# A change to a kernel

A Trainium2 kernel in raw Bass. Each change is traced through the code before it is run; then its result is given, and at the end why.

## The inputs

From the reference program:

~~~python
kernel_name = 'mk_hybrid_d1_jaxref_r8_5056f5'
~~~

The reference program's inputs, by name, type and shape:

~~~text
L0_attn_a_x: float32 [1, 2048, 128]
L0_attn_a_Wq: float32 [256, 128]
L0_attn_a_Wkv_down: float32 [64, 128]
L0_attn_a_Wk_up: float32 [256, 64]
L0_attn_a_Wv_up: float32 [256, 64]
L0_attn_a_Wo: float32 [128, 256]
L0_attn_b_w_qkv: float32 [128, 384]
L0_attn_b_b_qkv: float32 [384]
L0_attn_b_w_out: float32 [128, 128]
L0_attn_b_b_out: float32 [128]
L0_ffn_gate_w: float32 [128, 8]
L0_ffn_base_wgu: float32 [128, 704]
L0_ffn_base_wd: float32 [352, 128]
L0_ffn_exp_wgu: float32 [8, 128, 704]
L0_ffn_exp_wd: float32 [8, 352, 128]
~~~

## The kernel

This version passes the check below. Parts that the changes do not touch are left out, as marked.

~~~python
import numpy as np
import concourse.bass as bass
from concourse import mybir
from contextlib import ExitStack
F32 = mybir.dt.float32
F32R = mybir.dt.float32r
U32 = mybir.dt.uint32
ALU = mybir.AluOpType
ACT = mybir.ActivationFunctionType
AX = mybir.AxisListType
P = 128
T, D = 2048, 128
NT = T // P
QC = 512
NC = T // QC
TPC = QC // P
G = 4
HA, DA, RANK = 8, 32, 64
HB, DB = 16, 8
GA, GB = HA // G, HB // G
E, I = 8, 352
FT = [(0, 128), (128, 128), (256, 96)]
EPS = 1e-5
MASKED = -1e38
SA = 32
CA = 3 * SA
KA_ROWS = CA + 2
CB = 3 * DB
BANKS = 3
RING = {"A": [3, 4, 5], "B": [3, 4, 5, 7]}
VALUES, ONES = 6, 7
START_TURN_BANK = 7
TAIL_OUT, TAIL_TURN = 7, 5
START_BANKS = [0, 1, 2, 7]
SLOTS = 18
C_ID, C_COL = 0, 128
COLS = ["lo_qa", "lo_ka", "lo_lat", "neg_ka", "lo_qb", "lo_kb", "neg_kb", "zero"]
C_IOTA = C_COL + len(COLS)
C_ALL = C_IOTA + E
def constants():
    c = np.zeros((P, C_ALL), np.float32)
    r = np.arange(P)
    c[:, C_ID:C_ID + P] = np.eye(P)
    cols = {
        "lo_qa": (r // SA == 1),
        "lo_ka": (r // SA == 2),
        "lo_lat": (r >= RANK),
        "neg_ka": -1.0 * ((r == CA) | (r == CA + 1)),
        "lo_qb": (r % 32 // DB == 1),
        "lo_kb": (r % 32 // DB == 2),
        "neg_kb": -1.0 * ((r % 32 == CB) | (r % 32 == CB + 1)),
        "zero": 0 * r,
    }
    for i, n in enumerate(COLS):
        c[:, C_COL + i] = cols[n]
    c[:, C_IOTA:C_IOTA + E] = np.arange(E)[None, :]
    return c
def diagonal_masks():
    r = np.arange(P)
    return np.stack([np.where(r[None, :] > r[:, None], MASKED, 0),
                     np.where(r[None, :] < r[:, None], MASKED, 0)], axis=1).astype(np.float32)
class Order:
    EAGER = 0.0
    BEHIND = 2
    LAG = 0.25
    def __init__(self, kind):
        self.kind = kind
        self.a = kind == "A"
        self.groups = GA if self.a else GB
        if self.a:
            self.steps = [(g, c) for g in range(GA) for c in range(NC)]
        else:
            self.steps = [(g, c) for g in range(GB) for c in (range(NC) if g % 2 else reversed(range(NC)))]
        self.ahead = 1 if self.a else 3
        self.events, self.at, self.uses = [], {}, 0
        self.use_at = []
        self.freed_at, self.freed_by = {}, {"vector": 0, "activation": 0}
        self.tiles, self.tile_at, self.projections = 0, {}, 0
        self.key_count, self.key_at = 0, {}
        self.proj_at, self.last_tile_of_group, self.last_key_of_group = {}, {}, {}
        self.tensor, self.vector, self.activation = 0.0, 0.0, 0.0
        self.freed, self.ready, self.exp_done = [], {}, []
        self.build()
    def key_tiles(self, n):
        g, c = self.steps[n]
        if self.a:
            return [(k, QC, False) for k in range(NT)]
        ks = [(c * TPC + d, (d + 1) * P, True) for d in reversed(range(TPC))]
        return ks + [(k, QC, False) for k in range((c + 1) * TPC, NT)]
    def first_key_chunk(self, n):
        return 0 if self.a else self.steps[n][1]
    def width(self, n, q, k):
        return QC - P * q if not self.a and k == self.first_key_chunk(n) else QC
    def adder(self, n, k, h):
        if not self.a or k % 2 == 0:
            return None
        return "vector" if n == len(self.steps) - 1 and h >= G // 2 else "pool"
    def costs(self, use):
        kind = use[0]
        if kind == "max":
            w = self.width(use[1], *use[3:])
            return 0.0004 * w + (0.06 if w < QC or not self.a else 0), 0.06 + w / 960
        return {"q": (0.65, 0.7), "k": (0.45 if self.a else 0.65, 0.7), "lat": (0.65, 0.7), "v": (0.4, 0.6),
                "shift": (0.3, 0.65), "out": (0.9, 0.65), "turn": (0.3, 0.65)}[kind]
    def freer(self, use):
        return "activation" if self.a and use[0] in ("v", "shift") else "vector"
    def ring(self, *use):
        bank_free = self.freed[self.uses - len(RING[self.kind])] if self.uses >= len(RING[self.kind]) else 0
        pe, dve = self.costs(use)
        self.tensor = max(self.tensor, bank_free, self.when(use)) + pe
        who, done = self.freer(use), self.tensor
        if who == "activation" or use[0] in ("q", "k", "lat", "turn"):
            self.activation = done = max(self.activation, done + self.LAG) + 0.5
        if who == "vector":
            self.vector = done = max(self.vector, done + self.LAG) + dve
        self.freed.append(done + self.LAG)
        self.ready[use] = done + self.LAG
        self.use_at.append(use)
        self.freed_at[use] = self.freed_by[who]
        self.freed_by[who] += 1
        if use[0] == "max" and use[3] == TPC - 1 and use[4] == NC - 1:
            self.vector += 0.4
            self.ready["parts", use[1], use[2]] = self.vector + 3 * self.LAG
        self.at[use] = self.uses
        self.uses += 1
        if use[0] in ("q", "k", "lat"):
            self.proj_at[use] = self.projections
            self.projections += 1
        self.events.append(("ring", use))
    def for_group(self, g):
        heads = range(G) if self.a else [0]
        return [("k", g, h, c) for c in range(NC) for h in heads] + [("v", g, c) for c in range(NC)]
    def for_queries(self, n):
        kcs = range(self.first_key_chunk(n), NC)
        out = [("q", n, h) for h in (range(G) if self.a else [0])]
        for h in range(G):
            out += [("max", n, h, q, k) for q in range(TPC) for k in kcs]
            if self.a or h == G - 1:
                out.append(("shift", n, h if self.a else 0))
        return out
    def when(self, use):
        if use[0] == "max":
            _, n, h, _, _ = use
            keys = self.ready.get(("k", self.steps[n][0], G - 1 if self.a else 0, NC - 1), 0)
            return max(self.ready[("q", n, h if self.a else 0)], keys + (0 if self.a else 4))
        if use[0] == "shift":
            return self.ready["parts", use[1], use[2] if self.a else G - 1]
        return 0
    def prepare(self, todo):
        depth = len(RING[self.kind])
        while True:
            start = max(self.tensor, self.exp_done[self.tiles - BANKS] if self.tiles >= BANKS else 0)
            if self.uses >= depth and self.freed[self.uses - depth] > start - self.EAGER:
                return
            use = self.next_of(todo)
            if use is None:
                return
            self.ring(*use)
    def scores(self, n, k, h):
        _, width, diagonal = self.key_tiles(n)[k]
        self.events.append(("scores", n, k, h))
        start = max(self.tensor, self.exp_done[self.tiles - BANKS] if self.tiles >= BANKS else 0)
        self.tensor = start + 0.22 * width / QC + (0.06 if diagonal else 0)
        self.activation = max(self.activation, self.tensor + self.LAG) + 0.06 + width / 1200
        self.exp_done.append(self.activation + self.LAG)
        self.tile_at[n, k, h] = self.tiles
        self.tiles += 1
    def next_of(self, todo, force=False):
        if not todo:
            return None
        if force or self.when(todo[0]) <= self.tensor:
            return todo.pop(0)
        if todo[0][0] == "shift" and len(todo) > 1:
            use = todo[1]
            if (use[0] == "q" or use[0] == "max" and use[3] < TPC - 1) and self.when(use) <= self.tensor:
                return todo.pop(1)
        return None
    def build(self):
        if self.a:
            for c in range(NC):
                self.ring("lat", c)
        first = self.for_group(0)
        if not self.a:
            early = [("k", 0, 0, 0), ("k", 0, 0, 1), ("v", 0, 0), ("v", 0, 1)]
            for use in early:
                self.ring(*use)
                first.remove(use)
            self.events.append(("last_turn",))
        for use in first + self.for_queries(0):
            self.ring(*use)
        last = len(self.steps) - 1
        planned = 0
        todo, late = [], []
        for n, (g, c) in enumerate(self.steps):
            keys = self.key_tiles(n)
            if n % NC == 0 and g + 1 < self.groups:
                todo = self.for_group(g + 1) + todo
            while planned < min(last, n + self.ahead):
                planned += 1
                todo += self.for_queries(planned)
            for u in range(G * len(keys)):
# ... lines 202 to 213 left out
                self.prepare(todo)
            while todo and any(x[0] in ("q", "max", "shift") and x[1] == n + 1 for x in todo):
                self.ring(*(self.next_of(todo) or self.next_of(todo, force=True)))
            late = [(max(0, at - G * len(keys)), ev) for at, ev in late]
            self.last_tile_of_group[g] = self.tiles
            self.last_key_of_group[g] = self.key_count
# ... lines 220 to 248 left out
    def products(self, n, k, h, late, u):
        at = (n, k - 1) if k else (n - 1, len(self.key_tiles(n - 1)) - 1)
        if h == self.BEHIND and at[0] >= 0:
            self.values(at, late, u)
        count = self.key_count - 1
        if self.a and h == 0 and count % 2 == 0 and count >= 4:
            pair = (count - 4) // 2
            self.ones(pair)
            if pair % (NT // 2) == NT // 2 - 1:
                late.append((u + 1, ("weigh", pair // (NT // 2))))
    def values(self, at, late, u):
        self.events.append(("values", *at))
        self.tensor = max(self.tensor, self.exp_done[G * self.key_at[at] + G - 1]) + max(0.15, 1.0 * self.key_tiles(at[0])[at[1]][1] / QC)
        if at[1] == len(self.key_tiles(at[0])) - 1:
            self.events.append(("evacuate", at[0]))
            if not self.a:
                late.append((u + 3, ("weigh", at[0])))
    def ones(self, pair):
        self.events.append(("ones", pair))
        self.tensor += 1.0
def build(nc, x_in, wq_a, wkv_a, wk_a, wv_a, wo_a, wq_b, wk_b, wv_b, bq_b, bk_b, bv_b, wo_b, bo_b,
          gate_w, base_wgu, base_wd, exp_wgu, exp_wd, consts, masks, out):
    orders = {"A": Order("A"), "B": Order("B")}
    ctx = ExitStack()
    with ctx:
        def sb(name, shape, dt=F32):
            return ctx.enter_context(nc.sbuf_tensor(name, shape, dt))
        def sem(name):
            return ctx.enter_context(nc.semaphore(name))
        cst = sb("cst", [P, C_ALL])
        ident = cst[:, C_ID:C_ID + P]
        identr = sb("identr", [P, P], F32R)
        maskr = sb("maskr", [P, 2, P], F32R)
        ones = sb("ones", [P, 32])
        x = sb("x", [P, NT, D])
        xh = sb("xh", [P, T], F32R)
        xl = sb("xl", [P, T], F32R)
        kst = sb("kst", [P, 2, G, T], F32R)
        qst = sb("qst", [P, 2, G, QC], F32R)
        vst = sb("vst", [P, 2, NT, P])
        prob = sb("prob", [P, SLOTS, QC])
        tmp = sb("tmp", [P, 2, QC], F32R)
        flat = sb("flat", [P, T], F32R)
        mx = sb("mx", [P, 2, TPC, NC])
        mq = sb("mq", [P, 2, G, TPC])
        ct = sb("ct", [P, 2, TPC, P], F32R)
        o_sb = sb("o_sb", [P, QC])
        rinv = sb("rinv", [P, QC])
        rc = sb("rc", [P, QC // 32])
        ot = sb("ot", [P, QC])
        spare = prob[:].rearrange("p a n -> p (a n)")
        def in_spare(at, *shape):
            n = int(np.prod(shape))
            names = "abc"[:len(shape)]
            a = spare[:, at:at + n]
            if len(shape) == 1:
                return a
            return a.rearrange(f"p ({' '.join(names)}) -> p {' '.join(names)}", **dict(zip(names, shape)))
        xn = sb("xn", [P, 2, TPC, D])
        stats = sb("stats", [P, NT, 6])
        mv = sb("mv", [P, NT, 2])
        marker = sb("marker", [P, 2])
        ve = sb("ve", [P, NT])
        rs = sb("rs", [P, NT])
        newton = sb("newton", [P, TPC])
        minus_half = sb("minus_half", [P, TPC])
        mask_raw = in_spare(3072, 2, P)
        wq_raw, wqh, wql = in_spare(0, HA, KA_ROWS), sb("wqh", [P, HA, KA_ROWS], F32R), sb("wql", [P, HA, KA_ROWS], F32R)
# ... lines 317 to 326 left out
        bv_sb = sb("bv_sb", [P, D])
        bo_sb = ot[:, P:P + D]
        gw_raw, gwh, gwl = sb("gw_raw", [P, E]), sb("gwh", [P, E], F32R), sb("gwl", [P, E], F32R)
        wgu = vst[:, 0, :, :].rearrange("p t d -> p (t d)")[:, 0:4 * I].rearrange("p (a n) -> p a n", a=2)
        wd = [tmp[:, par, 0:len(FT) * D].bitcast(F32).rearrange("p (f d) -> p f d", d=D) for par in range(2)]
        split_at = [qst[:, par, :, :].rearrange("p h n -> p (h n)") for par in range(2)]
        wguh, wgul = ([a[:, i * 2 * I:(i + 1) * 2 * I] for a in split_at] for i in range(2))
        silu = in_spare(0, 2, QC)
        hid = in_spare(2 * QC, 2, len(FT), QC)
        lg, pr, top, cw2 = (in_spare(8 * QC + i * P, NT, E) for i in range(4))
        lmax = sb("lmax", [P, NT])
        lrecip = sb("lrecip", [P, NT])
        topi = in_spare(16 * QC + P, NT, 8).bitcast(U32)
        topf = sb("topf", [P, NT, 2])
        wtop = sb("wtop", [P, NT, 2])
        cw = sb("cw", [P, NT, E])
        ps = ctx.enter_context(nc.psum_tensor("ps", [P, 8, QC], F32))
        def bank_of(kind, m):
            od = orders[kind]
            for part, bank in ((0, TAIL_OUT), (3, TAIL_TURN)):
                if od.at[od.tail[part][0][1]] == m:
                    return bank
            return RING[kind][m % len(RING[kind])]
        def q_slot(od, n, h):
            return qst[:, n % 2, h if od.a else n // 2 % 2, :]
        Q_STEPS = {"A": 2, "B": 4}
        def col(name, rows=P):
            i = C_COL + COLS.index(name)
            return cst[0:rows, i:i + 1]
        loaded = {n: sem("loaded_" + n) for n in ("cst", "qa", "ca", "ka", "va", "small", "b", "masks")}
        loaded["x"] = [sem(f"loaded_x{c}") for c in range(NC)]
        weights_split = sem("weights_split")
        filled = sem("filled")
        S = {}
        for kind in "AB":
            for n in ("scores_ready", "exp_done", "values_done", "ring_full", "freed_by_vector", "freed_by_activation",
                      "high_ready", "evacuated", "inverted", "weighed", "shift_parts", "keys_ready"):
                S[kind, n] = sem(n + "_" + kind)
        chain = sem("vector_chain")
        pair_summed = {who: sem("pair_summed_by_" + who) for who in ("pool", "vector")}
        ones_done = sem("ones_done")
        var_ready, root_ready = sem("var_ready"), sem("root_ready")
        norm_ready, turned, high_done, parts_done = sem("norm_ready"), sem("turned"), sem("high_done"), sem("parts_done")
        logits_taken = sem("logits_taken")
        logits_ready, logits_shifted, exp_logits = sem("logits_ready"), sem("logits_shifted"), sem("exp_logits")
        gu_loaded = [sem("gu_loaded0"), sem("gu_loaded1")]
        gu_split, gate_ready, up_ready, silu_done, hidden_ready, down_ready, added = (
            sem(n) for n in ("gu_split", "gate_ready", "up_ready", "silu_done", "hidden_ready", "down_ready", "added"))
        stored = sem("stored")
        attention_done, biases_ready, bias_added = sem("attention_done"), sem("biases_ready"), sem("bias_added")
        NEXP = E + 1
        UNITS = NEXP * NC
        def loads_of(r, e):
            return r * (NEXP + 1 - e % 2) // 2 + e // 2 + 1
        SPLITS = ["wc", "wk", "wq", "wv", "gw", "wqb", "wkb", "wvb"]
        def split_count(name):
            return 2 * (SPLITS.index(name) + 1)
        def wait_freed(eng, kind, *use):
            od = orders[kind]
            eng.wait_ge(S[kind, "freed_by_" + od.freer(use)], od.freed_at[use] + 1)
        def wait_all_freed(eng, kind):
            for who, count in orders[kind].freed_before_tail.items():
                if count:
                    eng.wait_ge(S[kind, "freed_by_" + who], count)
        def tail_after(i, f):
            return {(0, 1): 0, (0, 2): 1, (1, 0): 2, (1, 1): 3}.get((i, f))
        def wait_parts(eng, r, c):
            if r % 2 == 0:
                eng.wait_ge(parts_done, NC * (r // 2) + c + 1)
            else:
                kind = "AB"[r // 2]
                wait_freed(eng, kind, "turn", c)
        def add_pair(queue, engine, od, n, k, h):
            key = od.key_at[n, k]
            queue.wait_ge(S["A", "exp_done"], G * key + h + 1)
            queue.wait_ge(S["A", "values_done"], key)
            first, second = prob[:, (G * (key - 1) + h) % SLOTS, :], prob[:, (G * key + h) % SLOTS, :]
            engine.tensor_tensor(first, first, second, ALU.add).then_inc(pair_summed[od.adder(n, k, h)], 1)
        def split_expert(queue, engine, r, e):
            par, n = e % 2, NEXP * r + e
            queue.wait_ge(gu_loaded[par], 48 * loads_of(r, e))
            if n:
                queue.wait_ge(gu_split, 2 * n)
            if e >= 2:
                queue.wait_ge(up_ready, len(FT) * NC * (n - 1))
            else:
                od = orders["AB"[r]]
                tiles = od.tile_at[len(od.steps) - 1, 0, 0] if e == 0 else od.tiles
                queue.wait_ge(S["AB"[r], "scores_ready"], tiles)
            engine.tensor_copy(wguh[par], wgu[:, par, :]).then_inc(gu_split, 1)
            queue.wait_ge(gu_split, 2 * n + 1)
            engine.tensor_tensor(wgul[par], wgu[:, par, :], wguh[par].bitcast(F32), ALU.subtract)\
                .then_inc(gu_split, 1)
        block = ctx.enter_context(nc.Block())
        @block.sync
        def _(sp):
# ... lines 423 to 433 left out
            def load_b():
                for dst, src in ((wqb_raw, wq_b), (wkb_raw, wk_b), (wvb_raw, wv_b), (wo_sb[:], wo_b),
                                 (bias[:, 0, :], bq_b), (bias[:, 1, :], bk_b)):
                    sp.dma_start(dst, src).then_inc(loaded["b"], 16)
                sp.dma_start(bv_sb[:], bv_b.broadcast_to([P, D])).then_inc(loaded["b"], 16)
                sp.dma_start(bo_sb, bo_b.broadcast_to([P, D])).then_inc(loaded["b"], 16)
            def load_expert(r, e, gu, down):
                par, n = e % 2, NEXP * r + e
                if e >= 2:
                    sp.wait_ge(gu_split, 2 * (n - 1))
                    sp.wait_ge(down_ready, NC * (n - 1))
                elif e == 0:
                    od = orders["AB"[r]]
                    last_use = max(od.proj_at, key=od.proj_at.get)
                    wait_freed(sp, "AB"[r], *last_use)
                    sp.wait_ge(S["AB"[r], "values_done"], od.last_key_of_group[od.groups - 2])
                sp.dma_start(wgu[:, par, :], gu).then_inc(gu_loaded[par], 16)
                sp.dma_start(wd[par][:, 0:2, :], down[0:256, :].rearrange("(f p) d -> p f d", p=P)).then_inc(gu_loaded[par], 16)
                sp.dma_start(wd[par][0:96, 2, :], down[256:I, :]).then_inc(gu_loaded[par], 16)
            def load_experts(r):
                load_expert(r, 0, base_wgu, base_wd)
                load_expert(r, 1, exp_wgu[0], exp_wd[0])
                if r == 0:
                    sp.wait_ge(attention_done, 1)
                    load_b()
                for e in range(1, E):
                    load_expert(r, e + 1, exp_wgu[e], exp_wd[e])
# ... lines 461 to 467 left out
                    sp.wait_ge(S["B", "scores_ready"], od.last_tile_of_group[g - 2])
# ... lines 469 to 478 left out
        def _(pool):
            n_split = [0]
            def split(hi, lo, raw):
                nc.gpsimd.tensor_copy(hi, raw).then_inc(weights_split, 1)
                n_split[0] += 1
                pool.wait_ge(weights_split, n_split[0])
                nc.gpsimd.tensor_tensor(lo, raw, hi.bitcast(F32), ALU.subtract).then_inc(weights_split, 1)
                n_split[0] += 1
            def power(i):
                c = i % NC
                pool.wait_ge(var_ready, i + 1)
                t = slice(c * TPC, (c + 1) * TPC)
                nc.gpsimd.tensor_tensor(rs[:, t], ve[:, t], minus_half[:], ALU.pow).then_inc(root_ready, 1)
            def attention(kind, r, events=None):
                od = orders[kind]
                for ev in events or od.events:
                    if ev[0] == "norm_a":
                        power(NC * r + ev[1])
# ... lines 497 to 506 left out
            nc.gpsimd.memset(ones[:], 1.0).then_inc(filled, 1)
            nc.gpsimd.memset(ct[:].bitcast(F32), 0.0).then_inc(filled, 1)
            pool.wait_ge(filled, 1)
            for c in range(NC):
# ... lines 511 to 524 left out
            pool.wait_ge(attention_done, 1)
            nc.gpsimd.memset(ct[:].bitcast(F32), 0.0).then_inc(filled, 1)
            nc.gpsimd.memset(vst[:, 1, :, :], 1.0).then_inc(filled, 1)
            nc.gpsimd.memset(kst[:].bitcast(F32), 0.0).then_inc(filled, 1)
# ... lines 529 to 547 left out
        def _(act):
            def high_part(i, bank):
                c = i % NC
                nc.scalar.activation(xh[:, c * QC:(c + 1) * QC], ps[:, bank, :], ACT.Identity).then_inc(high_done, 1)
            def attention(kind, r, events=None):
                od = orders[kind]
# ... lines 554 to 608 left out
            def ffn(r):
                def exp_of_logits(c):
                    act.wait_ge(logits_shifted, NC * r + c + 1)
                    t = slice(c * TPC, (c + 1) * TPC)
                    nc.scalar.activation(pr[:, t, :], lg[:, t, :], ACT.Exp).then_inc(exp_logits, 1)
                def turn(c):
                    act.wait_ge(turned, NC * (r + 1) + c + 1)
                    high_part(NC * (2 * r + 2) + c, 7 - c % 2)
# ... lines 617 to 643 left out
        def _(v):
            n_chain = [0]
            def link(ins):
                ins.then_inc(chain, 1)
                n_chain[0] += 1
                v.wait_ge(chain, n_chain[0])
            def norm_a(i):
                c = i % NC
                for t in range(c * TPC, (c + 1) * TPC):
                    last = nc.vector.bn_stats(stats[:, t, :], x[:, t, :])
                link(last)
                for t in range(c * TPC, (c + 1) * TPC):
                    last = nc.vector.bn_aggr(mv[:, t, :], stats[:, t, :])
                link(last)
                t = slice(c * TPC, (c + 1) * TPC)
                nc.vector.tensor_scalar(ve[:, t], mv[:, t, 1], EPS, None, ALU.add).then_inc(var_ready, 1)
            def norm_b(i):
                c = i % NC
                t = slice(c * TPC, (c + 1) * TPC)
                v.wait_ge(root_ready, i + 1)
                link(nc.vector.tensor_tensor(newton[:], rs[:, t], rs[:, t], ALU.mult))
                link(nc.vector.tensor_tensor(newton[:], newton[:], ve[:, t], ALU.mult))
                link(nc.vector.tensor_scalar(newton[:], newton[:], -0.5, 1.5, ALU.mult, ALU.add))
                link(nc.vector.tensor_tensor(rs[:, t], rs[:, t], newton[:], ALU.mult))
                for q in range(TPC):
                    t = c * TPC + q
                    last = nc.vector.tensor_scalar(xn[:, c % 2, q, :], x[:, t, :], mv[:, t, 0:1], rs[:, t:t + 1],
                                                   ALU.subtract, ALU.mult)
                last.then_inc(norm_ready, 1)
            def low_part(i, bank, signal):
                c = i % NC
                v.wait_ge(high_done, i + 1)
                nc.vector.tensor_tensor(xl[:, c * QC:(c + 1) * QC], ps[:, bank, :],
                                        xh[:, c * QC:(c + 1) * QC].bitcast(F32), ALU.subtract).then_inc(signal, 1)
            def attention(kind, r, events=None):
                od = orders[kind]
                full, free = S[kind, "ring_full"], S[kind, "freed_by_vector"]
                for ev in events or od.events:
                    if ev[0] == "last_turn":
# ... lines 683 to 695 left out
                    if ev[0] == "weigh":
# ... lines 697 to 702 left out
                        else:
                            v.wait_ge(S[kind, "evacuated"], n + 1)
                            sums, row = o_sb[:], DB
                        link(nc.vector.transpose(rinv[:], sums))
                        link(nc.vector.reciprocal(rc[:], rinv[:].rearrange("p (b r) -> p b r", r=32)[:, :, row]))
                        nc.vector.transpose(rinv[:], rc[:].rearrange("p (b r) -> p b r", r=1).broadcast_to([P, QC // 32, 32]))\
                            .then_inc(S[kind, "inverted"], 1)
                    if ev[0] == "scale" and ev[1] == len(od.steps) - 1:
                        v.wait_ge(S[kind, "evacuated"], ev[1] + 1)
                        v.wait_ge(S[kind, "inverted"], ev[1] + 1)
                        nc.vector.tensor_tensor(ot[:], o_sb[:], rinv[:], ALU.mult).then_inc(S[kind, "weighed"], 1)
                    if ev[0] != "ring" or od.freer(ev[1]) != "vector":
                        continue
                    use = ev[1]
                    m = od.at[use]
                    bank = bank_of(kind, m)
                    v.wait_ge(full, m + 1)
                    if use in od.proj_at:
# ... lines 721 to 734 left out
                        else:
                            _, n, h = use
                            rows = KA_ROWS if od.a else P
                            add = col("zero", rows) if od.a else bias[:, 0, od.steps[n][0]:od.steps[n][0] + 1]
                            dst = q_slot(od, n, h)[0:rows, :]
                            if n >= Q_STEPS[kind]:
                                v.wait_ge(S[kind, "scores_ready"], od.tile_at[n - Q_STEPS[kind] + 1, 0, 0])
                        nc.vector.scalar_tensor_tensor(dst, ps[0:rows, bank, :], add, tmp[0:rows, j % 2, :].bitcast(F32),
                                                       ALU.add, ALU.subtract).then_inc(free, 1)
                    elif use[0] == "v":
                        _, g, c = use
                        dst = vst[:, g % 2, c * TPC:(c + 1) * TPC, :]
                        if g >= 2 and c == 0:
                            v.wait_ge(S[kind, "values_done"], od.last_key_of_group[g - 2])
                        width = G * DB
                        for q in range(TPC):
                            ins = nc.vector.tensor_tensor(
                                dst[:, q, :].rearrange("p (h r) -> p h r", r=32)[:, :, 0:DB],
                                ps[:, bank, q * width:(q + 1) * width].rearrange("p (h r) -> p h r", r=DB),
                                bv_sb[:, g * width:(g + 1) * width].rearrange("p (h r) -> p h r", r=DB), ALU.add)
                        ins.then_inc(free, 1)
                    elif use[0] == "max":
                        _, n, h, q, k = use
                        first = od.first_key_chunk(n)
                        lo = P * q if (not od.a and k == first) else 0
                        nc.vector.reduce_max(mx[:, h % 2, q, k:k + 1], ps[:, bank, lo:QC], AX.X).then_inc(free, 1)
                        if q == TPC - 1 and k == NC - 1:
                            v.wait_ge(free, od.freed_at[use] + 1)
                            link(nc.vector.reduce_max(mq[:, n % 2, h, :], mx[:, h % 2, :, first:NC], AX.X))
                            par, at = (h % 2, CA) if od.a else (n % 2, 32 * h + CB)
                            before = ("shift", n - 2, 0) if not od.a else ("shift", n, h - 2) if h >= 2 else ("shift", n - 1, h + 2)
                            if before[1] >= 0:
                                v.wait_ge(full, od.at[before] + 1)
                            hi = ct[:, par, :, at:at + 1].rearrange("p t a -> p (t a)")
                            lo_part = ct[:, par, :, at + 1:at + 2].rearrange("p t a -> p (t a)")
                            link(nc.vector.tensor_copy(hi, mq[:, n % 2, h, :]))
                            nc.vector.tensor_tensor(lo_part, mq[:, n % 2, h, :], hi.bitcast(F32), ALU.subtract)\
                                .then_inc(S[kind, "shift_parts"], 1)
                    elif use[0] == "shift":
                        dst = q_slot(od, *use[1:])
                        nc.vector.tensor_tensor(dst, ps[:, bank, :], dst.bitcast(F32), ALU.add).then_inc(free, 1)
                    elif use[0] == "turn":
                        low_part(NC * r + use[1], bank, free)
                    elif use[0] == "out":
                        c = od.steps[use[1]][1]
                        if not od.a and use[1] == 0:
                            v.wait_ge(bias_added, 1)
                        xs = x[:, c * TPC:(c + 1) * TPC, :]
                        nc.vector.tensor_tensor(xs, ps[:, bank, :].rearrange("p (t d) -> p t d", d=P), xs, ALU.add)\
                            .then_inc(free, 1)
                    if ev == ("ring", ("out", len(od.steps) - 1)):
                        wait_freed(v, kind, *use)
                        nc.vector.memset(marker[:, 0:1], 0.0).then_inc(attention_done, 1)
                        v.wait_ge(attention_done, 1 if od.a else 2)
            def b_biases():
                v.wait_ge(loaded["b"], 128)
                v.wait_ge(filled, 4)
                link(nc.vector.tensor_scalar(bias[:, 2, :], bias[:, 0, :], col("lo_qb"), None, ALU.mult))
                nc.vector.tensor_scalar(bias[:, 3, :], bias[:, 1, :], col("lo_kb"), None, ALU.mult).then_inc(biases_ready, 1)
                v.wait_ge(biases_ready, 1)
                link(nc.vector.tensor_scalar(bias[:, 1, :], bias[:, 1, :], col("neg_kb"), None, ALU.add))
            def ffn(r):
                wide = [P, TPC, E]
                def route_a(c):
                    t = slice(c * TPC, (c + 1) * TPC)
                    v.wait_ge(logits_ready, NC * r + c + 1)
                    nc.vector.tensor_copy(lg[:, t, :], ps[:, 6 + c % 2, 0:TPC * E].rearrange("p (t e) -> p t e", e=E))\
                        .then_inc(logits_taken, 1)
                    v.wait_ge(logits_taken, NC * r + c + 1)
                    link(nc.vector.reduce_max(lmax[:, t], lg[:, t, :], AX.X))
                    nc.vector.tensor_tensor(lg[:, t, :], lg[:, t, :], lmax[:, t].rearrange("p (t a) -> p t a", a=1)
                                            .broadcast_to(wide), ALU.subtract).then_inc(logits_shifted, 1)
                def route_b(c):
                    t = slice(c * TPC, (c + 1) * TPC)
                    lsum, lrec = lmax[:, t], lrecip[:, t]
                    def spread(a, n=E):
                        return a.broadcast_to([P, TPC, n])
                    v.wait_ge(exp_logits, NC * r + c + 1)
                    link(nc.vector.reduce_sum(lsum, pr[:, t, :], AX.X))
                    link(nc.vector.reciprocal(lrec, lsum))
                    link(nc.vector.tensor_tensor(pr[:, t, :], pr[:, t, :], spread(lrec.rearrange("p (t a) -> p t a", a=1)),
                                                 ALU.mult))
                    for q in range(c * TPC, (c + 1) * TPC):
                        last = nc.vector.max(top[:, q, :], pr[:, q, :])
                    link(last)
                    for q in range(c * TPC, (c + 1) * TPC):
                        last = nc.vector.max_index(topi[:, q, :], top[:, q, :], pr[:, q, :])
                    link(last)
                    nc.vector.tensor_copy(topf[:, t, :], topi[:, t, 0:2])
                    link(nc.vector.tensor_tensor(lsum, top[:, t, 0], top[:, t, 1], ALU.add))
                    link(nc.vector.reciprocal(lrec, lsum))
                    link(nc.vector.tensor_tensor(wtop[:, t, :], top[:, t, 0:2],
                                                 spread(lrec.rearrange("p (t a) -> p t a", a=1), 2), ALU.mult))
                    iota = cst[:, C_IOTA:C_IOTA + E].rearrange("p (a e) -> p a e", a=1).broadcast_to(wide)
                    for i, dst in enumerate((cw[:, t, :], cw2[:, t, :])):
                        link(nc.vector.tensor_tensor(dst, iota, spread(topf[:, t, i:i + 1]), ALU.is_equal))
                        link(nc.vector.tensor_tensor(dst, dst, spread(wtop[:, t, i:i + 1]), ALU.mult))
                    link(nc.vector.tensor_tensor(cw[:, t, :], cw[:, t, :], cw2[:, t, :], ALU.add))
                def add_down(i):
                    e, c = divmod(i, NC)
# ... lines 835 to 847 left out
                def norm_a_after(c):
                    v.wait_ge(added, UNITS * r + (NEXP - 1) * NC + c + 1)
                    norm_a(2 * NC + c)
                def norm_b_after(c):
                    if c >= 2:
                        v.wait_ge(turned, NC + c - 1)
                    norm_b(2 * NC + c)
# ... lines 855 to 890 left out
            v.wait_ge(loaded["masks"], 16)
            link(nc.vector.tensor_copy(maskr[:], mask_raw))
            for c in range(NC + 2):
                if c < NC:
# ... lines 895 to 907 left out
        def _(pe):
            mm = nc.tensor.matmul
            def turn(i, bank):
                pe.wait_ge(norm_ready, i + 1)
                c = i % NC
                for q in range(TPC):
                    last = nc.tensor.transpose(ps[:, bank, q * P:(q + 1) * P], xn[:, c % 2, q, :], ident)
                return last
            def three(dst, wh, wl, xs, start=True, stop=True):
                a, b = xs
                mm(dst, wh, a, start=start, stop=False)
                mm(dst, wh, b, start=False, stop=False)
                return mm(dst, wl, a, start=False, stop=stop)
            def attention(kind, r, events=None):
# ... lines 922 to 925 left out
                for ev in events or od.events:
# ... lines 927 to 977 left out
                    elif ev[0] == "ring":
                        use = ev[1]
                        m = od.at[use]
                        bank = bank_of(kind, m)
                        if od.a and use in first_uses:
                            pe.wait_ge(weights_split, split_count(first_uses[use]))
                        if m >= depth and not events:
                            wait_freed(pe, kind, *od.use_at[m - depth])
                        if use[0] == "turn":
                            last = turn(NC * r + use[1], bank)
                        elif use[0] == "lat":
                            c = use[1]
                            wait_parts(pe, 0, c)
                            xs = (xh[:, c * QC:(c + 1) * QC], xl[:, c * QC:(c + 1) * QC])
                            last = three(ps[:, bank, :], wch[:], wcl[:], xs)
                        elif use[0] == "k" and od.a:
                            _, g, h, c = use
                            wait_freed(pe, kind, "lat", NC - 1)
                            dst, rhs = ps[0:KA_ROWS, bank, :], flat[:, c * QC:(c + 1) * QC]
                            mm(dst, wkh[:, g * G + h, :], rhs, start=True, stop=False)
                            last = mm(dst, wkl[:, g * G + h, :], rhs, start=False, stop=True)
                        elif use[0] == "v":
                            _, g, c = use
                            for q in range(TPC) if od.a else []:
                                lhs = flat[:, c * QC + q * P:c * QC + (q + 1) * P]
                                dst = ps[:, bank, q * P:(q + 1) * P]
                                mm(dst, lhs, wvh[:, g * P:(g + 1) * P], start=True, stop=False)
                                last = mm(dst, lhs, wvl[:, g * P:(g + 1) * P], start=False, stop=True)
                            for q in [] if od.a else range(TPC):
                                s = slice(c * QC + q * P, c * QC + (q + 1) * P)
                                w = slice(g * G * DB, (g + 1) * G * DB)
                                dst = ps[:, bank, q * G * DB:(q + 1) * G * DB]
                                mm(dst, xh[:, s], wvbh[:, w], start=True, stop=False)
                                mm(dst, xl[:, s], wvbh[:, w], start=False, stop=False)
                                last = mm(dst, xh[:, s], wvbl[:, w], start=False, stop=True)
                        elif use[0] == "k":
                            _, g, _, c = use
                            xs = (xh[:, c * QC:(c + 1) * QC], xl[:, c * QC:(c + 1) * QC])
                            last = three(ps[:, bank, :], wkbh[:, g, :], wkbl[:, g, :], xs)
                        elif use[0] == "q":
                            _, n, h = use
                            g, c = od.steps[n]
                            xs = (xh[:, c * QC:(c + 1) * QC], xl[:, c * QC:(c + 1) * QC])
                            if od.a:
                                last = three(ps[0:KA_ROWS, bank, :], wqh[:, g * G + h, :], wql[:, g * G + h, :], xs)
                            else:
                                last = three(ps[:, bank, :], wqbh[:, g, :], wqbl[:, g, :], xs)
                        elif use[0] == "max":
                            _, n, h, q, k = use
                            g, c = od.steps[n]
                            if q == 0 and k == od.first_key_chunk(n):
                                wait_freed(pe, kind, "q", n, h if od.a else 0)
                                if od.a:
                                    wait_freed(pe, kind, "k", g, G - 1, NC - 1)
                                else:
                                    pe.wait_ge(S[kind, "keys_ready"], 16 * G * (g + 1))
                            rows = CA if od.a else P
                            diagonal = not od.a and k == c
                            lo = P * q if diagonal else 0
                            lhs = q_slot(od, n, h)[0:rows, q * P:(q + 1) * P]
                            last = mm(ps[:, bank, lo:QC], lhs, kst[0:rows, g % 2, h, k * QC + lo:(k + 1) * QC],
                                      start=True, stop=not diagonal)
                            if diagonal:
                                last = mm(ps[:, bank, lo:lo + P], identr[:], maskr[:, 1, :], start=False, stop=True)
                        elif use[0] == "shift":
                            _, n, h = use
                            if od.a:
                                pe.wait_ge(S[kind, "shift_parts"], G * n + h + 1)
                                rows, par = KA_ROWS, h % 2
                            else:
                                pe.wait_ge(S[kind, "shift_parts"], G * (n + 1))
                                rows, par = P, n % 2
                            for q in range(TPC):
                                last = mm(ps[0:rows, bank, q * P:(q + 1) * P], ct[:, par, q, 0:rows], identr[:],
                                          start=True, stop=True)
                        elif use[0] == "out":
                            n = use[1]
                            g, c = od.steps[n]
                            pe.wait_ge(S[kind, "weighed"], n + 1)
                            for q in range(TPC):
                                last = mm(ps[:, bank, q * P:(q + 1) * P], ot[:, q * P:(q + 1) * P],
                                          wo_sb[:, g, :], start=True, stop=True)
                        last.then_inc(full, 1)
            def ffn(r):
                def logits(c):
                    if c == 0 and r == 0:
                        pe.wait_ge(weights_split, split_count("gw"))
                    if c >= 2 or r:
                        pe.wait_ge(logits_taken, NC * r + c - 1)
                    if c == TAIL_OUT - 6:
                        wait_freed(pe, "AB"[r], "out", len(orders["AB"[r]].steps) - 1)
                    for q in range(TPC):
                        s = slice(c * QC + q * P, c * QC + (q + 1) * P)
                        dst = ps[:, 6 + c % 2, q * E:(q + 1) * E]
                        mm(dst, xh[:, s], gwh[:], start=True, stop=False)
# ... lines 1073 to 1076 left out
                def down(i):
                    y = UNITS * r + i
                    pe.wait_ge(hidden_ready, (y + 1) * len(FT))
                    if y >= 2:
                        pe.wait_ge(added, y - 1)
                    if i == TAIL_TURN - 4:
                        wait_freed(pe, "AB"[r], "turn", NC - 1)
                    for q in range(TPC):
                        for f, (_, rows) in enumerate(FT):
                            last = mm(ps[:, 4 + y % 2, q * P:(q + 1) * P], hid[0:rows, y % 2, f, q * P:(q + 1) * P],
                                      wd[i // NC % 2][0:rows, f, :], start=f == 0, stop=f == len(FT) - 1)
                    last.then_inc(down_ready, 1)
                def turn_after(c):
                    if c >= 2:
                        pe.wait_ge(parts_done, NC + c - 1)
                    turn(2 * NC + c, 7 - c % 2).then_inc(turned, 1)
# ... lines 1093 to 1136 left out
def stack_heads(w, heads, width, parts, pitch):
    w = w.reshape(w.shape[0], heads, width)
    zero = np.zeros((w.shape[0], heads, pitch - parts * width), w.dtype)
    return np.concatenate([w] * parts + [zero], axis=2)
def kernel(L0_attn_a_x, L0_attn_a_Wq, L0_attn_a_Wkv_down, L0_attn_a_Wk_up, L0_attn_a_Wv_up, L0_attn_a_Wo,
# ... lines 1142 to 1180 left out
    args = [nc.dram_tensor("in_" + n, a.shape, mybir.dt.from_np(a.dtype), kind="ExternalInput").ap()
            for n, a in arrays.items()]
    out = nc.dram_tensor("out_x", (T, D), F32, kind="ExternalOutput").ap()
# ... lines 1184 to 1187 left out
~~~

## The check

Each version is built for the chip and then run in the instruction-level simulator with its race detector on. The run must end, and the outputs must be finite and agree with the reference within bounds. A version can fail by a data race, a semaphore race, a deadlock, NaN or inf, wrong values, a read of memory that it has not written, or a refusal by the build. The simulator fills memory that was never written with NaN and refuses most reads of bytes that still belong to an earlier tile.

## Change 1, to the kernel above

~~~diff
--- before.py
+++ after.py
@@ -60,7 +60,7 @@
     return np.stack([np.where(r[None, :] > r[:, None], MASKED, 0),
                      np.where(r[None, :] < r[:, None], MASKED, 0)], axis=1).astype(np.float32)
 class Order:
-    EAGER = 0.0
+    EAGER = -0.3
     BEHIND = 2
     LAG = 0.25
     def __init__(self, kind):
~~~

### Trace

1. One hunk: `EAGER = 0.0` becomes `EAGER = -0.3` in `Order`. It is read once among the printed lines, in `prepare`. It adds no operand or buffer. It moves "ring" events against "scores" and "values" events, so it touches PE, Vector and ACT queue order, the ring banks (`"A": [3, 4, 5]`, `"B": [3, 4, 5, 7]`) and the wait counts read from the order.

2. The test is `if self.uses >= depth and self.freed[self.uses - depth] > start - self.EAGER: return`. Formerly a use was placed only when its bank was free by `start`. Now it is placed if the bank frees by `start + 0.3`, so a burst continues while successive banks free at most 0.3 after the tensor clock.

3. Do the counts go stale? `at`, `freed_at`, `use_at`, `tile_at` and `last_key_of_group` are rebuilt from the new order. PE, ACT, Vector and Pool walk `od.events`. Thresholds follow, so the open question is circular waiting.

4. Can a "max" overtake its shift? `next_of` lets one jump only when `use[3] < TPC - 1`, so the `before` shift still precedes the last row. This closes irrespective of EAGER.

5. Query slots, B: the wait is on `od.tile_at[n - Q_STEPS[kind] + 1, 0, 0]`, that is step n-3. `ahead` is 3, so q of n is planned no earlier than step n-3. In the loop `self.prepare(todo)` stands last; lines 202 to 213, presumably holding the `scores` call, are left out. No cycle is seen here.

6. Order A, group keys: 16 k uses precede the v uses. A bank's round trip is 0.45+0.25+0.5+0.25+0.7+0.25 = 2.4 over three banks, 0.8 per use, against 0.45 of PE. The average gap 0.35 exceeds 0.3, so bursts break after about three. Sixteen k's do not fit in two units.

7. Order B, group values: Vector does `if g >= 2 and c == 0: v.wait_ge(S[kind, "values_done"], od.last_key_of_group[g - 2])`. For g = 2 these uses enter `todo` at n = 4 through `todo = self.for_group(g + 1) + todo`. The last key of group 0 gets its values from `products` with `h == self.BEHIND`, at (4, 0, 2). The prepares of u = 0 and u = 1 come before it.

8. Which count would be fatal? Eight uses are k0..k3, v0..v3. A ninth takes v0's bank, and PE runs `wait_freed(pe, kind, *od.use_at[m - depth])` for it. Vector cannot free v0 before `values_done`, which PE reaches only after the ninth use. Can nine fit?

9. Model for n = 4. Vector is the busier engine: about 40 maxes of 0.593 per step against about 40 exps of 0.487. The step end then forces the next step's maxes and shift. With the last shift ending at T, the first score ends at T+0.28. The k's end at 0.93, 1.58, 2.23, 2.88. Their vector ends are 2.63, 3.33, 4.03, 4.73, freed at 2.88, 3.58, 4.28, 4.98.

10. v0 starts at 2.88 and ends at 3.28. v1's bank frees at 3.58, exactly 0.3 later; v2 and v3 repeat 0.7 - 0.4 = 0.3. Under the old value each would return.

11. The tie needs rounding. The clock at n = 4 is past 64, likely 100 to 200. On grid 2^-46, 0.7 and 0.4 + 0.3 round to the same sum. On 2^-45 the right side is one unit larger. Neither satisfies `>`, so the burst goes on: v1 ends 3.98, v2 4.68, v3 5.38.

12. The ninth use: v0's modelled free time is 4.73+0.6+0.25 = 5.58, below 5.68. The model does not contain the `values_done` wait. The head of `todo` is then likely `("q", 5, 0)`, for which `when` returns 0. It is placed before u = 2, which closes the cycle of step 8. The same pattern offers itself at n = 8 for group 3.

13. Can another engine break it? Only PE increments `values_done`; PE executes its list in order and stops at the ninth use. The Trainium skill makes the engines independent streams joined by semaphores, so Vector's wait cannot be passed. Lines 202 to 213 might restrict `prepare`; they are left out.

14. Weighing: no new memory access and no stale count was found. The fault met first is the circular wait in B between q on PE and v0 on Vector. It rests on modelled times and an assumed saturated Vector, so it is probable, not certain. The forecast is a hang.

Verdict before the run: it deadlocks (chance of passing: 27 in 100).

### Result

The version deadlocked.

~~~text
DeadlockException: Deadlock detected!
simulate(): machine quiescent with 17 timeline(s) still parked — deadlock:
  core 0 I-1068: parked on SemWait { wait: SyncWait { sync_type: semaphore, id: 133, ant_name: Some("evacuated_B"), wait_mode: sem_ge_imm, wait_value: Some(4), wait_reg: None }, receive_overhead_ns: 8 }
  core 0 I-134: parked on SemWait { wait: SyncWait { sync_type: semaphore, id: 130, ant_name: Some("freed_by_vector_B"), wait_mode: sem_ge_imm, wait_value: Some(445), wait_reg: None }, receive_overhead_ns: 0 }
  core 0 I-18281: parked on SemWait { wait: SyncWait { sync_type: semaphore, id: 130, ant_name: Some("freed_by_vector_B"), wait_mode: sem_ge_imm, wait_value: Some(341), wait_reg: None }, receive_overhead_ns: 12 }
  core 0 I-3880: parked on SemWait { wait: SyncWait { sync_type: semaphore, id: 129, ant_name: Some("ring_full_B"), wait_mode: sem_ge_imm, wait_value: Some(346), wait_reg: None }, receive_overhead_ns: 4 }
  core 0 I-9358: parked on SemWait { wait: SyncWait { sync_type: semaphore, id: 128, ant_name: Some("values_done_B"), wait_mode: sem_ge_imm, wait_value: Some(40), wait_reg: None }, receive_overhead_ns: 7 }
[cut]
~~~

## Trying a fix

Steps 8 and 13 found it. Vector waits for `values_done_B` 40, the count of group 0, at v0 of group 2. `freed_by_vector_B` 341 is likely PE's ninth-use wait. The repair tried holds v behind those values in `when` and keeps Vector's wait, since `vst` needs it. The message is cut.

~~~diff
--- before.py
+++ after.py
@@ -146,4 +146,6 @@
         if use[0] == "shift":
             return self.ready["parts", use[1], use[2] if self.a else G - 1]
+        if use[0] == "v" and use[1] >= 2 and ("evacuate", NC * (use[1] - 1) - 1) not in self.events:
+            return float("inf")
         return 0
     def prepare(self, todo):
~~~

`next_of` now returns None for v of groups 2 and 3 until the last values event of group g - 2 stands earlier in the order, so PE no longer needs v0's bank first. The forced loop at the step's end comes after steps 4 and 8 have placed those values, so the infinite time should not reach `ring`. The new order may expose a wait in the left-out lines, but the other printed waits look backwards. Chance of passing: 87 in 100.

The patched version passed the check.

The pass confirms that holding "v" in `when` cures this order; the patched version was not run on a chip. The -0.3 stays. The patch orders slightly more than needed: the first four "v" uses could stand before the values event, since the circle needs the use that takes v0's bank. It gives up that overlap, and the uses queued behind "v" wait too. That no forced placement meets the infinite time leans on the left-out loop.

## Why change 1 failed

The rule is that a ring use which Vector frees only after `values_done` may be followed by at most three more uses ahead of that values event in PE's list, since kind B has four banks. `prepare` models no such wait. Before the change only the schedule protected these lines. A chip would hang: the Trainium skill's architecture page gives each engine its own instruction stream, synchronised only by semaphores.

The trace in hindsight. Step 8 decided it: the right cycle, Vector's wait against PE's bank reuse. Step 12 is false in "likely `("q", 5, 0)`": with q of step 5 unplaced, at most 16 group uses, 234 query uses, 3 outs and 4 k's, 257 in all, could precede this "v" use, yet its index is 340. ACT's likely wait for 346 makes the next projection use 345, so 344 is no q; 345 is likely q of step 7. Step 14's "between q on PE and v0 on Vector" repeats the error. Step 9's "forces the next step's maxes and shift" fails likewise: queries were placed nearly through step 6 already. The times of steps 9 to 12 were therefore a guess. Steps 5, 7, 12 and 13 rested on left-out lines, among them the increment of `values_done`. The failing run settles the doubt about group 2 and stopped before n = 8. The patched version holds groups 2 and 3 alike, so its pass does not show whether group 3 would have hung without the guard.

To carry over. When a constant that only steers a generated issue order changes, check every semaphore wait the timing model omits: a ring use must not stand on PE ahead of an event that Vector needs before it can free the bank which that use takes over.
